# Reordering the delta transpose, its hi/lo split and the bucket scatter across four of the five engine streams of the GNN phase

A Trainium2 kernel in raw Bass, reviewed for correctness before it was run.

## The reference

~~~python
import numpy as np
import jax
import jax.numpy as jnp
def _softmax(x, axis=-1):
    return jax.nn.softmax(x, axis=axis)
def _gelu(x):
    return jax.nn.gelu(x, approximate=True)
def _silu(x):
    return jax.nn.silu(x)
def _sigmoid(x):
    return jax.nn.sigmoid(x)
def _layernorm(x, axis=-1, eps=1e-05):
    m = jnp.mean(x, axis=axis, keepdims=True)
    v = jnp.var(x, axis=axis, keepdims=True)
    return (x - m) / jnp.sqrt(v + eps)
def _scatter_add(tgt, idx, src, axis=0):
    return tgt.at[idx].add(src)
def _segment_sum(src, seg, n):
    return jax.ops.segment_sum(src, seg, n)
kernel_name = 'mk_adj_ffn_d1_adj_r2_748388'
def setup_inputs(seed: int=0):
    np.random.seed(seed)
    _w = jnp.asarray
    def _rec_inputs():
        import jax
        import jax.numpy as jnp
        _gk = jax.random.key(seed)
        x = -0.0001538 + 1 * jax.random.normal(jax.random.fold_in(_gk, 1), (128, 128, 384), jnp.float32)
        _a = jax.random.bernoulli(jax.random.fold_in(_gk, 2), 0.03125, (128, 128, 128))
        _af = _a.astype(jnp.float32)
        adj = _af
        return (x, adj)
    x, adj = _rec_inputs()
    def _L0_gnn_setup():
        import jax, jax.numpy as jnp
        import numpy as np
        LN_EPS = 1e-12
        def _digcn_forward(hidden_state, adjacency_matrix, Wl, bl, Ws, bs, Wr, br, ln_w, ln_b):
            B, S, D = hidden_state.shape
            temper = jnp.asarray(D, jnp.float32) ** 0.5
            i = jnp.arange(S)
            upper = (i[None, :] > i[:, None]).astype(hidden_state.dtype)
            lower = (i[None, :] < i[:, None]).astype(hidden_state.dtype)
            def layer(h, params):
                wl, b_l, ws, b_s, wr, b_r, g, beta = params
                u = jnp.einsum('bid,bjd->bij', h, h) / temper
                a = jax.nn.softmax(u, axis=-1)
                delta = a * adjacency_matrix
                attn = delta / (jnp.sum(delta, axis=-1, keepdims=True) + 1e-10)
                hl = h @ wl.T + b_l
                hs = h @ ws.T + b_s
                hr = h @ wr.T + b_r
                diag_a = jnp.diagonal(attn, axis1=1, axis2=2)
                ctx = jnp.einsum('bij,bjd->bid', attn * upper, hl) + diag_a[..., None] * hs + jnp.einsum('bij,bjd->bid', attn * lower, hr)
                mean = ctx.mean(-1, keepdims=True)
                var = ctx.var(-1, keepdims=True)
                o = (ctx - mean) / jnp.sqrt(var + LN_EPS) * g + beta
                return (jax.nn.relu(o), None)
            out, _ = jax.lax.scan(layer, hidden_state, (Wl, bl, Ws, bs, Wr, br, ln_w, ln_b))
            return out
        key = jax.random.key(seed)
        ks = jax.random.split(key, 6)
        B, S, D, L = (8, 512, 384, 2)
        scale = (1.0 / D) ** 0.5
        hidden_state = jax.random.normal(ks[0], (B, S, D), jnp.float32)
        adjacency_matrix = (jax.random.uniform(ks[1], (B, S, S)) < 0.05).astype(jnp.float32)
        Wl = jax.random.normal(ks[2], (L, D, D), jnp.float32) * scale
        Ws = jax.random.normal(ks[3], (L, D, D), jnp.float32) * scale
        Wr = jax.random.normal(ks[4], (L, D, D), jnp.float32) * scale
        bl = jnp.zeros((L, D), jnp.float32)
        bs = jnp.zeros((L, D), jnp.float32)
        br = jnp.zeros((L, D), jnp.float32)
        ln_w = jnp.ones((L, D), jnp.float32)
        ln_b = jnp.zeros((L, D), jnp.float32)
        return dict(hidden_state=hidden_state, adjacency_matrix=adjacency_matrix, Wl=Wl, bl=bl, Ws=Ws, bs=bs, Wr=Wr, br=br, ln_w=ln_w, ln_b=ln_b)
    _L0_gnn_all = _L0_gnn_setup()
    _L0_gnn_in = {k: v for k, v in _L0_gnn_all.items() if k in ('Wl', 'bl', 'Ws', 'bs', 'Wr', 'br', 'ln_w', 'ln_b')}
    del _L0_gnn_all
    def _L0_ffn_setup():
        import jax, jax.numpy as jnp
        import numpy as np
        H = 384
        R = 64
        E = 8
        B, S = (8, 1024)
        key = jax.random.key(seed)
        ks = jax.random.split(key, 10)
        s_in = 1.0 / np.sqrt(H)
        s_r = 1.0 / np.sqrt(R)
        return {'x': jax.random.normal(ks[0], (B, S, H), dtype=jnp.float32), 'enc_w': jax.random.uniform(ks[1], (H, R), jnp.float32, -s_in, s_in), 'enc_b': jax.random.uniform(ks[2], (R,), jnp.float32, -s_in, s_in), 'sw_w': jax.random.uniform(ks[3], (R, E), jnp.float32, -s_r, s_r), 'sw_b': jax.random.uniform(ks[4], (E,), jnp.float32, -s_r, s_r), 'w1': jax.random.uniform(ks[5], (E, H, R), jnp.float32, -s_in, s_in), 'b1': jax.random.uniform(ks[6], (E, R), jnp.float32, -s_in, s_in), 'w2': jax.random.uniform(ks[7], (E, R, H), jnp.float32, -s_r, s_r), 'b2': jax.random.uniform(ks[8], (E, H), jnp.float32, -s_r, s_r)}
    _L0_ffn_all = _L0_ffn_setup()
    _L0_ffn_in = {k: v for k, v in _L0_ffn_all.items() if k in ('enc_w', 'enc_b', 'sw_w', 'sw_b', 'w1', 'b1', 'w2', 'b2')}
    del _L0_ffn_all
    return {'x': x, 'adj': adj, 'L0_gnn_Wl': _L0_gnn_in['Wl'], 'L0_gnn_bl': _L0_gnn_in['bl'], 'L0_gnn_Ws': _L0_gnn_in['Ws'], 'L0_gnn_bs': _L0_gnn_in['bs'], 'L0_gnn_Wr': _L0_gnn_in['Wr'], 'L0_gnn_br': _L0_gnn_in['br'], 'L0_gnn_ln_w': _L0_gnn_in['ln_w'], 'L0_gnn_ln_b': _L0_gnn_in['ln_b'], 'L0_ffn_enc_w': _L0_ffn_in['enc_w'], 'L0_ffn_enc_b': _L0_ffn_in['enc_b'], 'L0_ffn_sw_w': _L0_ffn_in['sw_w'], 'L0_ffn_sw_b': _L0_ffn_in['sw_b'], 'L0_ffn_w1': _L0_ffn_in['w1'], 'L0_ffn_b1': _L0_ffn_in['b1'], 'L0_ffn_w2': _L0_ffn_in['w2'], 'L0_ffn_b2': _L0_ffn_in['b2']}
def reference(x, adj, L0_gnn_Wl, L0_gnn_bl, L0_gnn_Ws, L0_gnn_bs, L0_gnn_Wr, L0_gnn_br, L0_gnn_ln_w, L0_gnn_ln_b, L0_ffn_enc_w, L0_ffn_enc_b, L0_ffn_sw_w, L0_ffn_sw_b, L0_ffn_w1, L0_ffn_b1, L0_ffn_w2, L0_ffn_b2):
    import jax
    import jax.numpy as jnp
    def _L0_gnn_ref(hidden_state, adjacency_matrix, Wl, bl, Ws, bs, Wr, br, ln_w, ln_b):
        import jax, jax.numpy as jnp
        import numpy as np
        LN_EPS = 1e-12
        def _digcn_forward(hidden_state, adjacency_matrix, Wl, bl, Ws, bs, Wr, br, ln_w, ln_b):
            B, S, D = hidden_state.shape
            temper = jnp.asarray(D, jnp.float32) ** 0.5
            i = jnp.arange(S)
            upper = (i[None, :] > i[:, None]).astype(hidden_state.dtype)
            lower = (i[None, :] < i[:, None]).astype(hidden_state.dtype)
            def layer(h, params):
                wl, b_l, ws, b_s, wr, b_r, g, beta = params
                u = jnp.einsum('bid,bjd->bij', h, h) / temper
                a = jax.nn.softmax(u, axis=-1)
                delta = a * adjacency_matrix
                attn = delta / (jnp.sum(delta, axis=-1, keepdims=True) + 1e-10)
                hl = h @ wl.T + b_l
                hs = h @ ws.T + b_s
                hr = h @ wr.T + b_r
                diag_a = jnp.diagonal(attn, axis1=1, axis2=2)
                ctx = jnp.einsum('bij,bjd->bid', attn * upper, hl) + diag_a[..., None] * hs + jnp.einsum('bij,bjd->bid', attn * lower, hr)
                mean = ctx.mean(-1, keepdims=True)
                var = ctx.var(-1, keepdims=True)
                o = (ctx - mean) / jnp.sqrt(var + LN_EPS) * g + beta
                return (jax.nn.relu(o), None)
            out, _ = jax.lax.scan(layer, hidden_state, (Wl, bl, Ws, bs, Wr, br, ln_w, ln_b))
            return out
        return _digcn_forward(hidden_state, adjacency_matrix, Wl, bl, Ws, bs, Wr, br, ln_w, ln_b)
    def _L0_ffn_ref(x, enc_w, enc_b, sw_w, sw_b, w1, b1, w2, b2):
        import jax, jax.numpy as jnp
        import numpy as np
        H = 384
        R = 64
        E = 8
        B, S = (8, 1024)
        b, s, d = x.shape
        xt = x.reshape(-1, d)
        x_enc = xt @ enc_w + enc_b
        route_prob = jax.nn.softmax(x_enc @ sw_w + sw_b, axis=-1)
        route_prob_max = jnp.max(route_prob, axis=-1)
        routes = jnp.argmax(route_prob, axis=-1)
        onehot = jax.nn.one_hot(routes, E, dtype=xt.dtype)
        h = jnp.einsum('td,edr->ter', xt, w1) + b1[None]
        h = jax.nn.gelu(h, approximate=False)
        h = h * onehot[..., None]
        out = jnp.einsum('ter,erd->td', h, w2) + onehot @ b2
        out = out * route_prob_max[:, None]
        return out.reshape(b, s, d)
    x = x + _L0_gnn_ref(_layernorm(x, axis=-1), adj, L0_gnn_Wl, L0_gnn_bl, L0_gnn_Ws, L0_gnn_bs, L0_gnn_Wr, L0_gnn_br, L0_gnn_ln_w, L0_gnn_ln_b)
    x = x + _L0_ffn_ref(_layernorm(x, axis=-1), L0_ffn_enc_w, L0_ffn_enc_b, L0_ffn_sw_w, L0_ffn_sw_b, L0_ffn_w1, L0_ffn_b1, L0_ffn_w2, L0_ffn_b2)
    return x
_drawn_inputs = setup_inputs
def setup_inputs(seed=0):
    import zlib
    import numpy as np
    out = dict(_drawn_inputs(seed))
    spreads = {'L0_gnn_bl': (0.0, 0.1),
     'L0_gnn_bs': (0.0, 0.415),
     'L0_gnn_br': (0.0, 0.1),
     'L0_gnn_ln_w': (1.0, 0.2),
     'L0_gnn_ln_b': (0.0, 0.1)}
    factors = {'L0_ffn_enc_b': 8.0, 'L0_ffn_sw_b': 3.521, 'L0_ffn_b1': 31.552, 'L0_ffn_b2': 5.045}
    for name, (base, spread) in spreads.items():
        noise = np.random.default_rng([zlib.crc32(name.encode()), seed]).standard_normal(out[name].shape)
        drawn = base * np.exp(spread * noise) if base else spread * noise
        out[name] = jnp.asarray(drawn.astype(out[name].dtype))
    for name, factor in factors.items():
        out[name] = (out[name] * factor).astype(out[name].dtype)
    return out
~~~

## The kernel before

This version passed the check below.

Parts that the change does not touch are left out, as marked.

~~~python
from contextlib import ExitStack
import numpy as np
import concourse.bass as bass
from concourse import mybir
F32 = mybir.dt.float32
F32R = mybir.dt.float32r
I32 = mybir.dt.int32
U32 = mybir.dt.uint32
ALU = mybir.AluOpType
ACT = mybir.ActivationFunctionType
AX_X = mybir.AxisListType.X
P = 128
LN_INPUT_EPS = 1e-5
LN_LAYER_EPS = 1e-12
DENOM_EPS = 1e-10
ADJS = 4
BODY = 8
HIGH, LOW = 64, 96
def build(nc, x, adj, Wl, bl, Ws, bs, Wr, br, ln_w, ln_b,
          enc_w, enc_b, sw_w, sw_b, w1, b1, w2, b2, out):
    B, S, D = x.shape
    L = Wl.shape[0]
    C = D // P
    E, _, R = w1.shape
    TOKENS = B * S
    T = 2
    TILE = T * P
    TILES = TOKENS // TILE + E
    CAP = TOKENS + TILE
    TAIL = E * CAP
    WORDS = D + 4
    SCALE, SHIFT, PROB, ID = D, D + 1, D + 2, D + 3
    BATCH = 4
    RING = 8
    FRONT, ROUNDER = TILE, float(1 << 23)
# ... lines 36 to 38 left out
    with ctx:
        def sb(name, shape, dt=F32, where=ctx):
            return where.enter_context(nc.sbuf_tensor(name, shape, dt))
        def sem(name):
            return ctx.enter_context(nc.semaphore(name))
        def per_layer(name):
            return [sem(f"{name}{l}") for l in range(L)]
        buckets = nc.dram_tensor("buckets", [TAIL + TILE, WORDS], F32, kind="Internal").ap()
        bank = [ctx.enter_context(nc.psum_tensor(f"bank{k}", [P, 512], F32)) for k in range(8)]
# ... lines 48 to 71 left out
        with gnn_ctx:
# ... lines 73 to 153 left out
            x1_bn_done, x1_stats_done, x1_eps_added, x1_rstd_done, x1_scale_ready = map(sem, (
                "x1_bn_done", "x1_stats_done", "x1_eps_added", "x1_rstd_done", "x1_scale_ready"))
            x1T_done, x1Thi_ready, x1Tlo_ready, logits_done, rows_taken, logits_turned, logits_read = map(sem, (
                "x1T_done", "x1Thi_ready", "x1Tlo_ready", "logits_done", "rows_taken", "logits_turned", "logits_read"))
            sums_built = sem("sums_built")
            neg_ready, lowest_done, below_ready, odds_ready, odds_sum_done, prob_ready = map(sem, (
# ... lines 160 to 171 left out
            own_done, max_done, negmax_ready, exp_done = map(sem, ("own_done", "max_done", "negmax_ready", "exp_done"))
            delta_ready, own_ready, deltaT_done, deltaThi_ready, deltaTlo_ready = map(sem, (
                "delta_ready", "own_ready", "deltaT_done", "deltaThi_ready", "deltaTlo_ready"))
            uphi_ready, downhi_ready, uplo_ready, downlo_ready = map(sem, (
                "uphi_ready", "downhi_ready", "uplo_ready", "downlo_ready"))
# ... lines 177 to 190 left out
            EXPO, TURNED = slice(P, 2 * P), slice(0, P)
            SLOT = (slice(0, P), slice(P + D, P + D + P))
            WINDOW = (slice(0, P + D), slice(P, P + D + P))
            SCORES = (slice(0, P), slice(D, P + D))
            SELF = (slice(P, P + D), slice(0, D))
            TURNED_X1, TURNED_X1_LAST = slice(2 * P, 4 * P), slice(3 * P, 4 * P)
            PART = P // BATCH
# ... lines 198 to 206 left out
            LAG = 2
            UNITS = L * B
            FIRST, LAST = LAG + 1 + 3 * RING, B - 2 - ADJS
            assert RING % ADJS == 0 and FIRST % 2 == 1
            TURN_LAG, LOGIT_LAG, CHOICE_LAG, PLACE_LAG, SCATTER_LAG = LAG + 2, LAG + 3, LAG + 4, LAG + 5, LAG + 6
# ... lines 212 to 245 left out
            def sample(i, key, lag):
                return None if isinstance(i, int) and not 0 <= i - lag < B else (i - lag, (key - lag) % RING)
            def batch_end(i, key, lag):
                s = sample(i, key, lag)
                return s if s and s[1] % BATCH == BATCH - 1 else None
            def leaving(i, key, half):
                for back in range(2):
                    end = batch_end(i, key, SCATTER_LAG + back)
                    if end and isinstance(end[0], int) and end[0] == B - 1:
                        return [(end[0], end[1], end[1] - n) for n in range(BATCH - 1, -1, -1)] if half == back == 0 else []
# ... lines 256 to 262 left out
            W_STEP, W_COPIES, PAD_STEP = 2, 4, FIRST - 1
# ... lines 264 to 270 left out
            CONST_LOADS, BIAS_LOADS, FFN_LOADS = 8, 3, C + 5
# ... lines 272 to 275 left out
            with nc.Block() as block:
# ... lines 277 to 336 left out
                def _(pe):
# ... lines 338 to 368 left out
                    def project_left(u, n, k):
                        pe.wait_ge(leftseed_ready, n + 1)
                        project(left_bank[:, 0:D], u[1], 0, k).then_inc(left_done, 1)
                    def project_right(u, n, k):
                        pe.wait_ge(rightseed_ready, n + 1)
                        project(right_bank[:, 0:D], u[1], 2, k).then_inc(right_done, 1)
                    def turn_delta(n):
                        pe.wait_ge(delta_ready, n + 1)
                        if isinstance(n, int) and n == 1:
# ... lines 378 to 381 left out
                    def aggregate(n, k):
# ... lines 383 to 397 left out
                        pe.matmul(o, down_lo, right_hi[:], start=False, stop=True, skip_group_check=True
                                  ).then_inc(ctx_done, 1)
                    def turn_x1_first(s, k, n):
                        pe.wait_ge(x1_ready, s + 1)
                        pe.wait_ge(deltaTlo_ready, n)
# ... lines 403 to 416 left out
                    def logits(s, k, n):
# ... lines 418 to 426 left out
                        last.then_inc(logits_done, 1)
                    def turn_logits(s, k, n):
                        pe.wait_ge(rows_taken, s + 1)
                        pe.wait_ge(sums_built, 3)
                        pe.wait_ge(deltaTlo_ready, n)
                        if after(s, 1):
                            pe.wait_ge(logits_read, s + 1 - BATCH)
                        pe.matmul(logits_of, logit_rows[:], pair_sums[:].rearrange("p t e -> p (t e)"),
                                  start=True, stop=True).then_inc(logits_turned, BATCH)
# ... lines 436 to 439 left out
                        if after(s, 1):
                            pe.wait_ge(placed_done, s + 1 - BATCH)
                        side = counts[k // BATCH]
                        pe.matmul(places_of, earlier[:], one_hot[:].rearrange("p t e -> p (t e)"), start=True, stop=False)
                        pe.matmul(places_of, ones[:], side[:, 0:BATCH, :].rearrange("p t e -> p (t e)"),
                                  start=False, stop=True).then_inc(places_done, BATCH)
                    def make_router():
                        pe.wait_ge(const_in, 16 * CONST_LOADS)
                        for c in range(C):
                            last = pe.transpose(setup_bank[0:R, c * P:(c + 1) * P], enc_in[:, c, :], ident[:])
                        last.then_inc(encT_done, 1)
                        pe.wait_ge(encT_made, 1)
                        pe.wait_ge(encb_made, 1)
                        for c in range(C):
                            pe.matmul(route_parts[:, c * E:(c + 1) * E], encT[:, c, :], sw_in[:], start=True, stop=True)
                        pe.matmul(route_parts[:, C * E:(C + 1) * E], encb_wide[:], sw_in[:],
                                  start=True, stop=True).then_inc(route_done, 1)
                    def turn_weights(l):
                        pe.wait_ge(wt_in[l], 16 * 3)
                        for m in range(3):
                            for dc in range(C):
                                n = (l * 3 + m) * C + dc
                                if n >= 3:
                                    pe.wait_ge(wT_lo_made, n - 2)
                                for oc in range(C):
                                    last = pe.transpose(weight_banks[n % 3][:, oc * P:(oc + 1) * P],
                                                        stage[:, m, l, oc, dc * P:(dc + 1) * P], ident[:])
                                last.then_inc(wT_done, 1)
                    def open_banks():
                        pe.wait_ge(wT_lo_made, 3 * C * L)
                        pe.wait_ge(wT_hi_made, 3 * C * L)
                        pe.wait_ge(ident_r_made, 1)
                        for b in (left_bank, right_bank, own_bank, *ctx_banks):
                            pe.matmul(b[:, 0:D], ident_r[:], wT_hi[:, 0, 0, 0, :], start=True, stop=True)
                        pe.matmul(own_bank[:, D:D + P], ident_r[:], wT_hi[:, 0, 0, 0, 0:P], start=False, stop=True,
                                  skip_group_check=True).then_inc(opened, 1)
                    def step(i, key):
                        for half, u, _, v, t in slots(i, key):
                            n = passed(i)
                            if u:
                                n, odd = number(u, half)
                                project_left(u, n, odd)
                                project_right(u, n, odd)
                            turning = half == 1 and sample(i, key, TURN_LAG)
                            routed = half == 0 and sample(i, key, LOGIT_LAG)
                            counted = half == 1 and batch_end(i, key, PLACE_LAG)
                            scored = half == 1 and batch_end(i, key, LOGIT_LAG)
                            if routed:
                                logits(*routed, n + 2 if t else UNITS)
                            if counted:
                                places(*counted, n, u)
                            if turning:
                                turn_x1_first(*turning, n)
                            if scored:
                                turn_logits(*scored, n)
                            if u:
                                turn_delta(n)
                            if turning:
                                turn_x1_last(*turning, n + 2 if t else UNITS)
                            if t:
                                turn_h(t, n + 2)
                            if v:
                                own_products(v, n + 1, 1 - odd)
                            if u:
                                aggregate(n, odd)
                            if u and isinstance(i, int) and i == 0:
                                make_router()
                    assert C == 3
                    pe.wait_ge(ident_made, 1)
                    turn_h((0, 0, 0), 0)
                    for l in range(L):
                        turn_weights(l)
                    open_banks()
                    turn_h((1, 0, 1), 1)
                    own_products((0, 0, 0), 0, 0)
                    steps(pe, step)
                    pe.wait_ge(counts_ready, B)
                    pe.wait_ge(placed_done, B)
                    pe.matmul(ends_of, ones[:], counts[(B // BATCH - 1) % 2][:, BATCH, :], start=True, stop=True
                              ).then_inc(ends_done, 1)
                    pe.wait_ge(table_done, 2)
                    pe.transpose(rows_of, per_tile["row"][0:TILES, :], ident[0:TILES, 0:TILES])
                    pe.transpose(experts_of, per_tile["expert_at_most"][0:TILES, :], ident[0:TILES, 0:TILES]
                                 ).then_inc(table_turned, 1)
                    pe.wait_ge(table_done, 3)
                    pe.matmul(twice_of, per_tile["twice_wide"][0:TILES, :], ident[0:TILES, 0:TILES], start=True, stop=True
                              ).then_inc(table_turned, 1)
                @block.scalar
                def _(act):
                    def exponentials(n, odd):
                        act.wait_ge(negmax_ready, n + 1)
                        if later(n):
                            act.wait_ge(delta_ready, n)
                        act.activation(score_bank[:, EXPO], own_bank[:, SCORES[odd]], ACT.Exp, bias=neg_max[odd][:, 0:1],
                                       scale=float(D) ** -0.5, accum_out=exp_sum[odd][:, 0:1]).then_inc(exp_done, 1)
                    def seed_left(u, n):
                        if later(n):
                            act.wait_ge(leftlo_ready, n)
                            act.wait_ge(lefthi_ready, n)
# ... lines 539 to 569 left out
                    def high_right(n):
                        act.wait_ge(right_done, n + 1)
                        act.copy(right_hi[:], right_bank[:, 0:D]).then_inc(righthi_ready, 1)
                    def high_deltaT(n):
                        act.wait_ge(deltaT_done, n + 1)
                        if later(n):
                            act.wait_ge(downhi_ready, n)
                        act.copy(turned_hi[:], turned_bank[:, TURNED]).then_inc(deltaThi_ready, 1)
                    def take_logits(s, k):
                        act.wait_ge(logits_done, s + 1)
# ... lines 580 to 614 left out
                        if copy == 0:
                            act.wait_ge(ffn_in, 16 * FFN_LOADS)
                            if e > 1:
                                act.wait_ge(w2_low_made, 2 * (e - 1))
                            act.copy(w2_spare_top[e % 2][R:P, :], w2_top[R:P, e, :].bitcast(F32)).then_inc(w2_spare_made, 1)
                        elif copy == 1:
                            act.copy(w2_spare_bottom[e % 2][R:P, :], w2_bottom[R:P, e, :].bitcast(F32)
                                     ).then_inc(w2_spare_made, 1)
                        elif copy == 2:
                            act.copy(w2_top[0:R, e, :], w2_top[0:R, e, :].bitcast(F32))
                        else:
                            act.wait_ge(w2_spare_made, 2 * (e + 1))
                            act.copy(w2_bottom[0:LOW, e, :], w2_bottom[0:LOW, e, :].bitcast(F32)).then_inc(w2_high_made, 1)
                    def high_weights(l):
                        for m in range(3):
                            for dc in range(C):
                                n = (l * 3 + m) * C + dc
                                act.wait_ge(wT_done, n + 1)
                                act.copy(w_hi(l, m, dc), weight_banks[n % 3][:, 0:D]).then_inc(wT_hi_made, 1)
                    def step(i, key):
                        for half, u, _, v, t in slots(i, key):
                            n = passed(i)
                            finished = half == 1 and sample(i, key, LAG + 1)
                            turned_over = half == 0 and sample(i, key, LOGIT_LAG)
                            compared = half == 0 and batch_end(i, key, CHOICE_LAG)
                            if u:
                                n, odd = number(u, half)
                                seed_left(u, n)
                                seed_right(u, n)
                            if turned_over:
                                high_x1T(turned_over[0], n)
                            if u:
                                exponentials(n, odd)
                                if half == (0 if isinstance(i, int) and i < LAG else 1) and known(i + 2, 0, key + 2):
                                    normalise_x(i + 2, key % 2)
                                self_term(n, odd)
                            if v:
                                seed_own(v, n + 1, 1 - odd)
                            if w2_turn(i, half):
                                split_w2(*w2_turn(i, half))
                            if u:
                                high_left(n)
                            if finished:
                                relu(finished[0])
                            if u:
                                high_right(n)
                                high_deltaT(n)
                            if t:
                                copy_hT(n + 2, odd, t[1], turned_over)
                            elif turned_over:
                                take_logits(*turned_over)
                            if compared:
                                route_odds(compared[0])
                    act.dma_start(enc_in[:], enc_w.rearrange("(c p) r -> p c r", p=P)).then_inc(const_in, 16)
                    act.dma_start(sw_in[:], sw_w).then_inc(const_in, 16)
                    act.dma_start(encb_col[:], enc_b.rearrange("(r a) -> r a", a=1)).then_inc(const_in, 16)
                    act.dma_start(swb_all[:], sw_b.partition_broadcast(P)).then_inc(const_in, 16)
                    normalise_x(0, 0)
                    copy_hT(0, 0, 0, None)
                    normalise_x(1, 1)
                    for l in range(L):
                        high_weights(l)
                    act.wait_ge(opened, 1)
                    copy_hT(1, 1, 0, None)
                    act.wait_ge(bias_loaded, 16 * BIAS_LOADS)
                    seed_own((0, 0, 0), 0, 0)
                    steps(act, step)
                @block.vector
                def _(dve):
                    def x_stats(s, k):
                        dve.wait_ge(x_loaded[k], 8 * (s - k) + 16)
                        if later(s):
                            dve.wait_ge(ln1_stats_done, s)
                        dve.bn_stats(ln1_bn[:], x_in[k][:]).then_inc(ln1_bn_done, 1)
                    def x_moments(s):
                        dve.wait_ge(ln1_bn_done, s + 1)
                        if later(s):
                            dve.wait_ge(ln1_scale_ready, s)
                        dve.nop(nofuse=True)
                        dve.bn_aggr(ln1_mv[:], ln1_bn[:]).then_inc(ln1_stats_done, 1)
                    def row_maximum(n, odd):
                        dve.wait_ge(own_done, n + 1)
                        dve.tensor_reduce(row_max[odd][:], own_bank[:, SCORES[odd]], AX_X, ALU.max).then_inc(max_done, 1)
                        dve.wait_ge(max_done, n + 1)
                        dve.tensor_scalar(neg_max[odd][:], row_max[odd][:], -float(D) ** -0.5, None,
                                          ALU.mult).then_inc(negmax_ready, 1)
                    def masked_sums(u, n, odd):
                        s, l, key = u
                        dve.wait_ge(exp_done, n + 1)
# ... lines 704 to 751 left out
                    def low_right(n):
                        dve.wait_ge(righthi_ready, n + 1)
                        dve.tensor_tensor(right_lo[:], right_bank[:, 0:D], right_hi[:].bitcast(F32), ALU.subtract
                                          ).then_inc(rightlo_ready, 1)
                    def low_deltaT(n):
                        dve.wait_ge(deltaThi_ready, n + 1)
                        if later(n):
                            dve.wait_ge(downlo_ready, n)
# ... lines 760 to 790 left out
                    def read_logits(s, k):
# ... lines 792 to 796 left out
                        dve.tensor_tensor(neg_logits[:], logits_of.rearrange("p (t e) -> p t e", e=E),
                                          rows[:, first:first + BATCH, SCALE].unsqueeze(2).broadcast_to([P, BATCH, E]),
                                          ALU.mult).then_inc(logits_read, BATCH)
                        dve.wait_ge(logits_read, s + 1)
                        dve.tensor_tensor(neg_logits[:], neg_logits[:],
                                          route_nb[:].unsqueeze(1).broadcast_to([P, BATCH, E]), ALU.add
# ... lines 803 to 939 left out
                        dve.tensor_scalar(encT[:], turned_enc.rearrange("r (c p) -> r c p", c=C), enc_mean[:, 0:1], None,
                                          ALU.subtract).then_inc(encT_made, 1)
                    def router():
                        dve.wait_ge(route_done, 1)
                        by_chunk = route_parts[:, 0:C * E].rearrange("p (c e) -> p c e", c=C)
                        dve.tensor_scalar(route_w[:], by_chunk, -1.0, None, ALU.mult).then_inc(route_w_made, 1)
                        dve.tensor_tensor(route_nb[:], route_parts[:, C * E:(C + 1) * E], swb_all[:], ALU.add
                                          ).then_inc(route_w_made, 1)
                        dve.wait_ge(route_w_made, 2)
                        dve.tensor_copy(route_pair[:, :, 0:E], route_w[:]).then_inc(route_w_made, 1)
                        dve.wait_ge(route_w_made, 3)
                        dve.tensor_tensor(route_pair[:, :, E:2 * E], route_w[:], route_pair[:, :, 0:E].bitcast(F32),
                                          ALU.subtract)
                        dve.tensor_scalar(route_nb[:], route_nb[:], -1.0, None, ALU.mult).then_inc(route_made, 1)
                    def step(i, key):
                        for half, u, w, v, _ in slots(i, key):
                            finished = half == 1 and sample(i, key, LAG + 1)
                            measured = half == 1 and sample(i, key, TURN_LAG)
                            routed = half == 0 and sample(i, key, LOGIT_LAG)
                            scored = half == 1 and batch_end(i, key, LOGIT_LAG)
                            weighed = half == 0 and batch_end(i, key, CHOICE_LAG)
                            chosen = half == 1 and batch_end(i, key, CHOICE_LAG)
                            numbered = half == 0 and batch_end(i, key, PLACE_LAG)
                            counted = half == 1 and batch_end(i, key, PLACE_LAG)
                            if half == 0 and isinstance(i, int) and i < LAG:
                                x_stats(i + 2, key % 2)
                                x_moments(i + 2)
                            if u:
                                n, odd = number(u, half)
                            if routed:
                                low_x1T(routed[0])
                            if u:
                                masked_sums(u, n, odd)
                            if w:
                                ctx_stats(*number(w, 1 - half))
                            if u:
                                denominator(n, odd)
                            if w:
                                centre(w, *number(w, 1 - half))
                                scale_shift(w, *number(w, 1 - half))
                            if u:
                                low_left(n)
                                low_right(n)
                            if scored:
                                if u:
                                    dve.wait_ge(deltaThi_ready, n + 1)
                                read_logits(*scored)
                            if u:
                                low_deltaT(n)
                            if half == 0 and known(i + 2, 0, key + 2) and not (isinstance(i, int) and i < LAG):
                                x_stats(i + 2, key % 2)
                                x_moments(i + 2)
                            if measured:
                                x1_stats(*measured)
                            if finished:
                                residual(*finished)
                            if w2_turn_before(i, half):
                                low_w2(*w2_turn_before(i, half))
                            if counted:
                                read_places(counted[0])
                            if v:
                                row_maximum(n + 1, 1 - odd)
                            if scored:
                                compare_logits(scored[0])
                            if weighed:
                                weigh(*weighed)
                            if chosen:
                                choose(chosen[0])
                            if numbered:
                                number_rows(*numbered)
                            if counted:
                                destinations(*counted)
                    assert C == 3
                    constants()
                    for s in range(2):
                        x_stats(s, s)
                        x_moments(s)
                    for l in range(L):
                        low_weights(l)
                    row_maximum(0, 0)
                    def first_steps(i, key):
                        step(i, key)
                        if isinstance(i, int) and i == 0:
                            dve.wait_ge(filled, 1)
                            dve.wait_ge(const_in, 16 * CONST_LOADS)
                            dve.tensor_scalar(encb_wide[:], ones[0:R, :], encb_col[:, 0:1], None, ALU.mult
                                              ).then_inc(encb_made, 1)
                            centre_encoder()
                            router()
                    steps(dve, first_steps)
                    tile_table()
                @block.gpsimd
                def _(pool):
# ... lines 1033 to 1051 left out
                    def count(s, k):
# ... lines 1053 to 1071 left out
                        pool.tensor_tensor(now[:, 4:5, :], now[:, 4:5, :], one_hot[:, 0:1, :], ALU.add
                                           ).then_inc(counts_ready, BATCH)
                    def scatter(s, slot):
                        pool.wait_ge(dest_ready, s + 1)
                        pool.nop(nofuse=True)
                        pool.indirect_dma_start(
                            buckets, bass.IndirectOffsetOnAxis(ap=dest_words[:, slot:slot + 1].bitcast(U32), axis=0),
                            rows[:, slot, :], None
                        ).then_inc(scattered[slot], 16)
                    def cut_high(n):
                        pool.wait_ge(deltaThi_ready, n + 1)
                        if later(n):
                            pool.wait_ge(ctx_done, n)
# ... lines 1085 to 1098 left out
                        if not isinstance(n, int) or n > 1:
                            pool.wait_ge(eps_added, n - 1)
                        pool.nop(nofuse=True)
                        pool.tensor_scalar(denom_sq[odd][:], denom[odd][:], denom[odd][:, 0:1], LN_LAYER_EPS,
                                           ALU.mult, ALU.mult).then_inc(denomsq_done, 1)
                    def layer_scale(n, odd):
                        pool.wait_ge(stats_done, n + 1)
                        pool.wait_ge(denomsq_done, n + 1)
                        pool.tensor_tensor(var_e[odd][:], mv[odd][:, 1:2], denom_sq[odd][:], ALU.add
                                           ).then_inc(eps_added, 1)
                        pool.wait_ge(eps_added, n + 1)
                        if not isinstance(n, int) or n > 1:
                            pool.wait_ge(tail_done, n - 1)
                        pool.tensor_tensor(out_scale[odd][:], var_e[odd][:], minus_half[:, 0:1], ALU.pow
                                           ).then_inc(scale_ready, 1)
                    def x_scale(s):
                        pool.wait_ge(ln1_stats_done, s + 1)
                        if later(s):
                            pool.wait_ge(h0_ready, s)
                        pool.nop(nofuse=True)
                        pool.tensor_scalar(ln1_t[:], ln1_mv[:, 1:2], LN_INPUT_EPS, None, ALU.add
                                           ).then_inc(ln1_eps_added, 1)
                        pool.wait_ge(ln1_eps_added, s + 1)
                        pool.tensor_tensor(ln1_scale[:], ln1_t[:], minus_half[:, 0:1], ALU.pow
                                           ).then_inc(ln1_rstd_done, 1)
                        pool.wait_ge(ln1_rstd_done, s + 1)
                        pool.nop(nofuse=True)
                        pool.tensor_scalar(ln1_shift[:], ln1_mv[:, 0:1], ln1_scale[:, 0:1], -1.0,
                                           ALU.mult, ALU.mult).then_inc(ln1_scale_ready, 1)
                    def step(i, key):
                        for half, u, w, _, t in slots(i, key):
                            if half == 0 and isinstance(i, int) and i < LAG:
                                x_scale(i + 2)
                            if w:
                                layer_scale(*number(w, 1 - half))
                            if u:
                                n, odd = number(u, half)
                                square_denominator(n, odd)
                            measured = half == 1 and sample(i, key, TURN_LAG)
                            chosen = half == 0 and batch_end(i, key, PLACE_LAG)
                            if chosen:
                                count(*chosen)
                            for s, k, slot in leaving(i, key, half):
                                scatter(s, slot)
                            if u:
                                cut_high(n)
                                cut_low(n)
                            if half == 0 and known(i + 2, 0, key + 2) and not (isinstance(i, int) and i < LAG):
                                x_scale(i + 2)
                            if measured:
                                x1_scale(*measured)
                            if t:
                                split_hT(n + 2, odd, t[1])
                    pool.memset(minus_half[:], -0.5)
                    pool.memset(ident[:], 0.0).then_inc(zeroed, 1)
                    pool.wait_ge(zeroed, 1)
                    pool.nop(nofuse=True)
                    pool.affine_select(out=ident[:], in_=ident[:], compare_op=ALU.not_equal, fill=1.0,
                                       base=0, pattern=[[-1, P]], channel_multiplier=1).then_inc(ident_made, 1)
                    x_scale(0)
                    split_hT(0, 0, 0)
                    x_scale(1)
                    split_hT(1, 1, 0)
                    for e in range(E):
                        pool.memset(rank[:, e:e + 1], float(E - e))
                    pool.memset(pair_sums[:], 0.0).then_inc(sums_built, 1)
                    pool.wait_ge(sums_built, 1)
                    pool.nop(nofuse=True)
                    for part in range(2):
                        if part == 1:
                            pool.wait_ge(sums_built, 2)
                            pool.nop(nofuse=True)
                        pool.affine_select(out=pair_sums[:], in_=pair_sums[:], compare_op=ALU.not_equal, fill=1.0,
                                           base=-E * part, pattern=[[-PART, BATCH], [-1, E]], channel_multiplier=1
                                           ).then_inc(sums_built, 1)
                    pool.wait_ge(filled, 1)
                    pool.affine_select(out=earlier[:], in_=ones[:], compare_op=ALU.is_gt, fill=0.0,
                                       base=0, pattern=[[1, P]], channel_multiplier=-1)
                    pool.iota(ids[:], pattern=[[P, BATCH]], base=0, channel_multiplier=1,
                              allow_small_or_imprecise_dtypes=True).then_inc(ids_made, 1)
                    pool.wait_ge(pads_cleared, 1)
                    pool.iota(pads[:].bitcast(I32)[:, :, ID], pattern=[[1, T]], base=TOKENS, channel_multiplier=T
                              ).then_inc(pads_made, 1)
                    for name, pattern, base, by_partition in (
                            ("bases", [[CAP, E]], FRONT, 0), ("experts", [[1, E + 1]], 0, 0), ("number", [[1, 1]], 0, 1),
                            ("straight", [[1, 1]], FRONT, TILE), ("lower", [[1, E], [-1, E]], 0, 0), ("position", [[1, T]], 0, T)):
                        pool.iota(per_tile[name][:], pattern=pattern, base=base, channel_multiplier=by_partition,
                                  allow_small_or_imprecise_dtypes=True).then_inc(row_consts, 1)
                    pool.wait_ge(row_consts, 6)
                    pool.nop(nofuse=True)
# ... lines 1189 to 1192 left out
        with ffn_ctx:
            def ring_sb(n, name, shape, dt=F32):
                return [sb(f"{name}{k}", shape, dt, ffn_ctx) for k in range(n)]
            OUT_RING = 4
# ... lines 1197 to 1218 left out
            OUTPUT, GELUS, DEPTH = 4, 4, 5
# ... lines 1220 to 1422 left out
_INS = ["x", "adj", "L0_gnn_Wl", "L0_gnn_bl", "L0_gnn_Ws", "L0_gnn_bs", "L0_gnn_Wr", "L0_gnn_br",
        "L0_gnn_ln_w", "L0_gnn_ln_b", "L0_ffn_enc_w", "L0_ffn_enc_b", "L0_ffn_sw_w", "L0_ffn_sw_b",
        "L0_ffn_w1", "L0_ffn_b1", "L0_ffn_w2", "L0_ffn_b2"]
_OUTS = [((128, 128, 384), "float32")]
def kernel(**inputs):
# ... lines 1428 to 1433 left out
    for name in _INS:
        a = _np.ascontiguousarray(inputs[name])
        arrays[f"in_{name}_dram"] = a
        args.append(nc.dram_tensor(f"in_{name}_dram", a.shape, _mybir.dt.from_np(a.dtype), kind="ExternalInput").ap())
    for i, (shape, dtype) in enumerate(_OUTS):
        dt = _mybir.dt.from_np(_np.dtype(dtype))
        args.append(nc.dram_tensor(f"out_{i}_dram", shape, dt, kind="ExternalOutput").ap())
# ... lines 1441 to 1445 left out
~~~

## The change

The change shortens the path from the masked softmax to the aggregation. PE transposes delta before the right projection, ScalarE and VectorE split the transposed delta right after the left projection's split, and Pool cuts the triangles before it issues the scatters. The first x1 transposes (`turn_x1_first`) and the logit turn, which share the transposed delta's bank, move behind the split of the current unit, so their waits rise from `n` to `n + 1`. A wait on `logits_read` guards the next delta transpose against the logits that VectorE now reads later.

~~~diff
--- before.py
+++ after.py
@@ -478,23 +478,26 @@
                             n = passed(i)
                             if u:
                                 n, odd = number(u, half)
                                 project_left(u, n, odd)
-                                project_right(u, n, odd)
                             turning = half == 1 and sample(i, key, TURN_LAG)
                             routed = half == 0 and sample(i, key, LOGIT_LAG)
                             counted = half == 1 and batch_end(i, key, PLACE_LAG)
                             scored = half == 1 and batch_end(i, key, LOGIT_LAG)
+                            read_back = half == 0 and batch_end(i, key, LOGIT_LAG + 1)
                             if routed:
                                 logits(*routed, n + 2 if t else UNITS)
+                            if u:
+                                if read_back:
+                                    pe.wait_ge(logits_read, read_back[0] + 1)
+                                turn_delta(n)
+                                project_right(u, n, odd)
                             if counted:
                                 places(*counted, n, u)
                             if turning:
-                                turn_x1_first(*turning, n)
+                                turn_x1_first(*turning, n + 1 if u else n)
                             if scored:
-                                turn_logits(*scored, n)
-                            if u:
-                                turn_delta(n)
+                                turn_logits(*scored, n + 1 if u else n)
                             if turning:
                                 turn_x1_last(*turning, n + 2 if t else UNITS)
                             if t:
                                 turn_h(t, n + 2)
@@ -653,13 +656,13 @@
                             if w2_turn(i, half):
                                 split_w2(*w2_turn(i, half))
                             if u:
                                 high_left(n)
+                                high_deltaT(n)
                             if finished:
                                 relu(finished[0])
                             if u:
                                 high_right(n)
-                                high_deltaT(n)
                             if t:
                                 copy_hT(n + 2, odd, t[1], turned_over)
                             elif turned_over:
                                 take_logits(*turned_over)
@@ -978,15 +981,12 @@
                                 centre(w, *number(w, 1 - half))
                                 scale_shift(w, *number(w, 1 - half))
                             if u:
                                 low_left(n)
+                                low_deltaT(n)
                                 low_right(n)
                             if scored:
-                                if u:
-                                    dve.wait_ge(deltaThi_ready, n + 1)
                                 read_logits(*scored)
-                            if u:
-                                low_deltaT(n)
                             if half == 0 and known(i + 2, 0, key + 2) and not (isinstance(i, int) and i < LAG):
                                 x_stats(i + 2, key % 2)
                                 x_moments(i + 2)
                             if measured:
@@ -1137,13 +1137,13 @@
                             measured = half == 1 and sample(i, key, TURN_LAG)
                             chosen = half == 0 and batch_end(i, key, PLACE_LAG)
                             if chosen:
                                 count(*chosen)
-                            for s, k, slot in leaving(i, key, half):
-                                scatter(s, slot)
                             if u:
                                 cut_high(n)
                                 cut_low(n)
+                            for s, k, slot in leaving(i, key, half):
+                                scatter(s, slot)
                             if half == 0 and known(i + 2, 0, key + 2) and not (isinstance(i, int) and i < LAG):
                                 x_scale(i + 2)
                             if measured:
                                 x1_scale(*measured)
~~~

## The check

The check is the build for the chip, then a run in the instruction-level simulator with its race detector on. The run must end, and the outputs must be finite and agree with the reference within bounds. The ways it can end:

A. it passes
B. a data race: two accesses to the same memory (SBUF, PSUM or DRAM) that nothing orders, a PSUM bank conflict among them
C. a semaphore race: a wait that different increments can meet, or an increment or clear that is not ordered with a wait and can change what the wait sees
D. deadlock or hang: instructions wait on each other for ever, whether the build finds the cycle, the simulator stops, or the run times out
E. NaN or inf turns up in an output or on the way
F. wrong values: finite, but they differ from the reference by more than the check allows
G. a read of memory that was never written or still holds another tile's data, or an access out of bounds
H. the build refuses the kernel: no space, an operand or instruction that the hardware rules do not allow, or a check of the builder such as low-precision accumulation
I. the chip stops the program with an error

## The review, before the run

Several helper bodies and the bank map are left out, so bank sharing is inferred from the visible waits.

**Turned bank, PE writes.** TURNED (0:P), TURNED_X1 (2P:4P) and `logits_of` appear to share one bank. `turn_x1_first` and `turn_logits` wait on `deltaTlo_ready` although their columns differ from TURNED. Both now follow `turn_delta(n)` and wait for `n + 1`, after ScalarE's and VectorE's reads for unit n. Safe.

`turn_delta` of the next step waits `logits_read >= read_back[0] + 1`. `batch_end(i+1, key+1, LOGIT_LAG+1)` names the sample scored in step i, and the count is a multiple of BATCH. With B = 128, s = 123 is scored at i = 128. Half 0 of i = 129 has no `u`, so that wait is skipped. `read_logits` itself executes `dve.wait_ge(logits_read, s + 1)` before the later `delta_ready` increment, so the order still holds.

**Turned bank, ScalarE against VectorE.** This place deserves the least trust.
- Before, DVE ran `read_logits`, then `low_deltaT(n)`. `deltaTlo_ready >= n + 1` therefore also proved that the logits had been read.
- Now `low_deltaT(n)` comes first, then `low_right(n)`, then `read_logits`. `deltaTlo_ready` no longer covers that read.
- In half 0 of the next step ScalarE runs `high_x1T(turned_over[0], n)`, which reads TURNED_X1. Its `n` most plausibly feeds a `deltaTlo_ready` wait.

First occurrence: s = 3 is scored in step 8, half 1, and step 9, half 0 runs `high_x1T` for sample 4. ScalarE's route there goes through `high_right`, `copy_hT`, `seed_left` and `seed_right`. Of these, `seed_left` visibly waits for `leftlo_ready`, and the right seed presumably waits for `rightlo_ready`. Both are incremented before `read_logits`. `x1T_done` comes from PE's `turn_x1_last`, which does not wait for `logits_read`. `negmax_ready` would cover the read, but `exponentials` comes after `high_x1T`. The new PE wait also comes too late, because `logits` stands before it and presumably needs the high half of x1T first.

No visible edge orders the two reads. The Trainium skill's PSUM page counts two engines on one bank and quadrant as a collision, reads against reads included, even at disjoint columns. In time the logits read probably finishes well before, so the outcome depends on the detector judging by order. The old `dve.wait_ge(deltaThi_ready, n + 1)` before `read_logits` suggests such pairs were being kept apart.

**places_of.** `places(*counted, n, u)` now follows `turn_delta` with unchanged arguments. The `u` argument, and `read_places` just before `row_maximum`, fit the score bank guarded by `delta_ready`. If it lay in the turned bank, it would collide with `high_deltaT(n)`.

**Deadlock.** PE's `turn_delta(n)` needs `masked_sums(n)`, which needs `exponentials(n)`; both are still earlier in their streams. `high_deltaT` needs `downhi_ready >= n`, from the previous unit. `low_deltaT` similarly needs the previous `downlo_ready`. `project_right` needs only `seed_right`. PE's `n + 1` waits need `low_deltaT(n)`, whose inputs are all earlier than PE's wait. No cycle found.

**Scatter.** It still follows `square_denominator(n)` and now also follows the cuts. The tightest slot appears to be scattered in half 0 of the step whose half 1 runs the reusing `residual`. No cycle is visible.

**SBUF reuse.** `turned_hi` and `turned_lo` keep their `downhi_ready` and `downlo_ready` waits. `right_hi` and `right_lo` are rewritten only after `project_right(n)`, which follows `aggregate(n-1)`. Safe.

**Counts, shapes, numerics.** Each helper still runs as often as before; no increment, operand or dtype changes. `turn_h` stays after `project_right`, so the hT buffers are not overwritten early.

Chances: A 34, B 53, C 2, D 6, E 1, F 2, G 1, H 1, I 0.

Forecast: B

## The result

The version failed with a data race.

~~~text
PsumBankConflict: PSUM bank conflict (core 0): Activation READ(bank1) and the earlier DVE READ(bank1) both use PSUM bank 1, partitions 0-31, and nothing orders them: the earlier instruction is DVE instruction #312 and engine Activation is only synchronized with DVE instructions through #311. Two engines may not access one 2048-byte PSUM bank within the same 32-partition quadrant at the same time, reads included and whether or not their bytes overlap (here partitions 0-127 on DVE and 0-127 on Activation): the bank is one single-ported RAM per partition and the hardware does not arbitrate. On trn2 the NEFF runs to completion and NRT reports TRAINIUM_NC_ERROR_TYPE_PSUM_COLLISION (NRT_EXEC_COMPLETED_WITH_ERR, code 1004), a colliding read can return corrupted data and a colliding Activation or DVE write is mostly dropped; measured for every pairing of a PE write, an Activation read or write and a DVE read or write in one block, clean across quadrants and across banks. Order the two with a semaphore wait, or put them on different banks. (neuron-cc's scheduler fences such pairs, in a pass concourse does not run; Tile serializes the accesses to each PSUM bank.)
Prior Instruction I-27065 : DVE TensorTensor out=[dt.float32@neg_logits_set:[[32, 128], [1, 32]]] in=[dt.float32@bank1_set+128:[[512, 128], [1, 32]], dt.float32@rows_set+384:[[3104, 128], [388, 4], [0, 8]]] op=AluOpType.mult  update:S[logits_read]+=4
Current Instruction I-17684 : ACT TensorCopy out=[dt.float32r@x1T_hi_set:[[384, 128], [1, 256]]] in=[dt.float32@bank1_set+256:[[512, 128], [1, 256]]]  update:S[x1Thi_ready]++1
~~~

## The repair

A later version passed the same check. Against the failing version:

~~~diff
--- before.py
+++ after.py
@@ -639,18 +639,21 @@
                             n = passed(i)
                             finished = half == 1 and sample(i, key, LAG + 1)
                             turned_over = half == 0 and sample(i, key, LOGIT_LAG)
                             compared = half == 0 and batch_end(i, key, CHOICE_LAG)
                             if u:
                                 n, odd = number(u, half)
                                 seed_left(u, n)
                                 seed_right(u, n)
                             if turned_over:
+                                read_back = batch_end(i, key, LOGIT_LAG + 1)
+                                if read_back:
+                                    act.wait_ge(logits_read, read_back[0] + 1)
                                 high_x1T(turned_over[0], n)
                             if u:
                                 exponentials(n, odd)
                                 if half == (0 if isinstance(i, int) and i < LAG else 1) and known(i + 2, 0, key + 2):
                                     normalise_x(i + 2, key % 2)
                                 self_term(n, odd)
                             if v:
                                 seed_own(v, n + 1, 1 - odd)
                             if w2_turn(i, half):
~~~

## Why

**The fault.** Two reads of PSUM bank 1, on two engines, lost the edge that kept them apart. VectorE reads the turned logits in `read_logits`: the prior instruction is the multiply into `neg_logits`, from bank1 at element 128. ScalarE reads the transposed x1 in `high_x1T`: the current instruction writes `x1T_hi` from bank1 at element 256, which is the start of `TURNED_X1`. Their columns differ, but both cover partitions 0-127 of one bank, so the detector requires an order.

**How the edge was lost.** Before the change, VectorE ran `low_left`, `low_right`, `read_logits`, `low_deltaT`. A wait for the previous unit's `deltaTlo_ready` therefore also proved that the logits had been read. The change moved `low_deltaT(n)` ahead of `low_right(n)`, so `read_logits` now comes last of the four. No increment of `leftlo_ready`, `deltaTlo_ready` or `rightlo_ready` for that unit follows the logits read any more.

In the next step, half 0, ScalarE runs `seed_left`, `seed_right`, then `high_x1T(turned_over[0], n)`. `seed_left` visibly waits for `leftlo_ready`. The waits of `seed_right` and `high_x1T` are not visible. The message says that ScalarE is synchronised with VectorE through #311 while the read is #312. That fits an edge ending at the instruction just before the logits read, which in the code shown is `low_right` (the first lines of `read_logits` are left out).

With real numbers, assuming steps and `key` count from 0 (`LOGIT_LAG` is `LAG + 3`, or 5), sample 3 ends a batch and is scored in step 8, half 1. Step 9, half 0, runs `high_x1T` for sample 4. The message names no trip, so this is the first place where the pattern can arise, not necessarily the reported one.

**Why the new guard did not help.** The change added `pe.wait_ge(logits_read, read_back[0] + 1)` before `turn_delta` on PE. It protects the next delta transpose, and through `deltaT_done` the later `high_deltaT`. `high_x1T` stands earlier in ScalarE's step than `high_deltaT` and takes nothing from that guard.

**The repair.** Two parts of ScalarE's step do the work: `read_back = batch_end(i, key, LOGIT_LAG + 1)` and `act.wait_ge(logits_read, read_back[0] + 1)`, directly before `high_x1T`. In step 9 `read_back[0]` is 3, so the wait is for 4. The multiply that reads the bank carries `.then_inc(logits_read, BATCH)` with `BATCH` equal to 4, as the message's `S[logits_read]+=4` confirms. The wait is thus met by completion of the conflicting read itself.

This is a real ordering edge and cures the fault. The last batch, scored in step 132, needs no such wait, because step 133 has no sample for `high_x1T`. The only other line in the printed repair is the `if read_back:` between them. The PE reorder, the raised `n + 1` waits, the earlier `high_deltaT` and the moved scatter all remain in the version that passed, so none of them had to be undone.

**Not settled.** The exact wait that ordered the pair before the change is not shown. A `deltaTlo_ready` wait driven by the `n` argument of `high_x1T` is the likely one. Whether the two reads would overlap in time is not shown either. Moving `read_logits` back in front of `low_deltaT` alone would not do: `turn_logits` now waits for `deltaTlo_ready` to reach `n + 1`, which `low_deltaT(n)` is to raise, so `read_logits` would wait for a PE result that waits for a later VectorE instruction. This was not run.

## On a chip

It would do harm if the two reads overlapped in time: the PSUM page of the Trainium skill says that ScalarE and VectorE reading one bank and quadrant together raise a collision error (status 1004) and mostly return wrong data, at disjoint columns too. The code as changed has no wait that forbids the overlap, but nothing shown says how often it would happen.

## The review in hindsight

The review was right, in both letter and place. The deciding step was to compare VectorE's old and new order and conclude that "`deltaTlo_ready` no longer covers that read", then to follow ScalarE to `high_x1T` in half 0 of the next step and test the visible and presumed waits on the way. It found that the visible and presumed seed waits end before `read_logits`, which agrees with the message's "only synchronized with DVE instructions through #311".

It also saw that the added PE wait "comes too late" to protect this read. The bank map and the body of `high_x1T` are left out, and the review marked both as inferred. The tool's bank1 offsets 128 and 256 confirm the shared bank. No real flaw shows in the argument.

## What to carry to other kernels

When an instruction moves past another on the same engine, list every wait elsewhere that relied on the old order: a semaphore incremented by the later one may also have vouched for the earlier. Check each other engine that touches the same PSUM bank and quadrant, reads against reads and disjoint columns included. A guard placed on one engine does not cover a second engine that reaches the bank before anything that depends on that guard.
